# A change to a kernel

A Trainium2 kernel in raw Bass. Each change is traced through the code before it is run; then its result is given, and at the end why.

## The inputs

From the reference program:

~~~python
kernel_name = 'mk_prb_d2_jaxref_r8_7a3868'
~~~

The reference program's inputs, by name, type and shape:

~~~text
L0_attn_x: float32 [4, 512, 128]
L0_attn_w_qkv: float32 [128, 384]
L0_attn_w_out: float32 [128, 128]
L0_ffn_w_up: float32 [8, 512, 128]
L0_ffn_w_down: float32 [8, 128, 512]
L0_ffn_b_up: float32 [8, 512]
L0_ffn_b_down: float32 [8, 128]
L0_ffn_w_router: float32 [8, 128]
L1_attn_Wq: float32 [128, 128]
L1_attn_bq: float32 [128]
L1_attn_Wk: float32 [128, 128]
L1_attn_bk: float32 [128]
L1_attn_Wv: float32 [128, 128]
L1_attn_bv: float32 [128]
L1_attn_Wo: float32 [128, 128]
L1_attn_bo: float32 [128]
L1_ffn_w_gate: float32 [352, 128]
L1_ffn_w_up: float32 [352, 128]
L1_ffn_w_down: float32 [128, 352]
~~~

## The kernel

This version passes the check below. Parts that the changes do not touch are left out, as marked.

~~~python
from contextlib import ExitStack
import concourse.bass as bass
from concourse import mybir
ALU = mybir.AluOpType
ACT = mybir.ActivationFunctionType
AX_X = mybir.AxisListType.X
F32 = mybir.dt.float32
F32R = mybir.dt.float32r
BF16 = mybir.dt.bfloat16
U16 = mybir.dt.uint16
I32 = mybir.dt.int32
P = 128
B, T, D = 4, 512, 128
NT = B * T // P
TB = T // P
H, C = 16, 8
HG = 4
CH = H // HG
NCH = B * CH
E, U = 8, 512
UT = U // P
I = 352
IC = [P, P, I - 2 * P]
Q_STEPS = 15
QB = 16
WIN = 32
KP = 3
KR = KP * KP * C
KM = KR + KP
RING = 4
# ... lines 31 to 37 left out
STORED = {"q": 16 * KP, "k": 16}
# ... lines 39 to 46 left out
    fills = []
    wide = [P * (t + 1) for t in range(TB)]
# ... lines 49 to 59 left out
def kernel_body(nc, a, out):
    ctx = ExitStack()
    with ctx:
        def sb(name, shape, dt=F32):
            return ctx.enter_context(nc.sbuf_tensor(name, shape, dt))
        def sem(name):
            return ctx.enter_context(nc.semaphore(name))
        ps = [ctx.enter_context(nc.psum_tensor(f"bank{i}", [P, 512], F32)) for i in range(8)]
        NQ = TB * I
        q_rows = [nc.dram_tensor(f"q_rows{n}", [B, C, KP, H, T], BF16).ap() for n in range(2)]
        k_rows = [nc.dram_tensor(f"k_rows{n}", [B, KP, C, H, T], BF16).ap() for n in range(2)]
        x = sb("x", [P, NT, D])
        xn = sb("xn", [P, TB, D])
        xt = sb("xt", [P, T])
# ... lines 74 to 76 left out
        mv = sb("mv", [P, NT, 2])
        rs = sb("rs", [P, 5, NT])
        wqkv = [sb(f"wqkv{n}", [P, 3, D]) for n in range(2)]
        wqk_hi = [sb(f"wqk_hi{n}", [P, 2, D], F32R) for n in range(2)]
        wqk_lo = [sb(f"wqk_lo{n}", [P, 2, D], F32R) for n in range(2)]
# ... lines 82 to 84 left out
        wrt = sb("wrt", [P, E])
# ... lines 86 to 89 left out
        wdn = sb("wdn", [P, E * UT, D])
        zero = sb("zero", [P, HG * C])
        ident = sb("ident", [P, P])
        identb = sb("identb", [P, P], BF16)
        mask = [[sb("mask_q0", [P, P], BF16), sb("mask_k0", [P, P], BF16)],
                [sb("mask_q1", [P, P + WIN], BF16), sb("mask_k1", [P, P + WIN], BF16)]]
        parts = sb("parts", [P, 2, KP, T], BF16)
        pair = sb("pair", [P, 2, T])
        rest = po_sb = att_t = pair
        v_all = sb("v_all", [P, NT, D])
        logits = sb("logits", [P, NT, E])
        rank = sb("rank", [P, NT, E])
        top = sb("top", [P, 4, NT, E])
        tops = sb("tops", [P, 6, NT])
        gates = sb("gates", [P, NT, E])
        gates_t = xt[0:E]
        q_ring = sb("q_ring", [P, RING, HG, T], BF16)
        k_ring = sb("k_ring", [P, RING, HG, T], BF16)
# ... lines 108 to 120 left out
        def cut(at, n):
            return flat[:, at:at + n]
        own = cut(arena_own, 2 * PBANKS * 512 - arena_own)
        up_v, q_v = own[:, 0:NQ], own[:, NQ:2 * NQ]
        q_w = own[:, 2 * NQ:2 * NQ + NQ // 2].bitcast(BF16)
        q_c, q_t = (q_v.bitcast(BF16)[:, i * NQ:(i + 1) * NQ] for i in range(2))
# ... lines 127 to 140 stand in the diff
            return ps[3], ps[6], ps[7]
        wup = wdn[:].rearrange("p u d -> p (u d)")
        s_x = sem("s_x")
        WEIGHTS = ("wqkv0", "wrt", "wqkv1", "wo0", "wo1", "biases", "b_dn", "b_up", "wup", "wdn", "w_rows")
        s_w = {name: sem(f"s_{name}") for name in WEIGHTS}
        s_const = sem("s_const")
        s_chain = sem("s_chain")
        s_pool = sem("s_pool")
        S = {}
        def s(name, n=0):
            if (name, n) not in S:
                S[name, n] = sem(f"{name}_{n}")
            return S[name, n]
        layers = range(2)
# ... lines 155 to 161 stand in the diff
                s(name, n)
            for r in range(RING):
                s(f"qk_loaded{r}", n)
                s(f"m_loaded{r}", n)
        for name in ("gated", "up_mm", "gelued", "down_mm", "down_read", "gt_turned", "gt_moved", "exp2",
# ... lines 167 to 173 stand in the diff
        W1 = P + WIN
# ... lines 175 to 177 left out
        p2[1] = [Fill([(h, t, W1 * t, W1) for t in range(TB - 1)], (W1, 0, TB - 1, 1), []) for h in range(HG)]
# ... lines 179 to 183 left out
        def run_steps(eng, n, step, first=2):
# ... lines 185 to 196 left out
        def last_shares(n, it, k, half, share):
            at = 2 * (k + 2) + half
# ... lines 199 to 208 stand in the diff
            for e in range(E):
# ... lines 210 to 223 left out
        def wait(eng, sm, value):
            if not isinstance(value, int) or value > 0:
                eng.wait_ge(sm, value)
        block = ctx.enter_context(nc.Block())
        @block.sync
# ... lines 229 to 236 stand in the diff
            for name, dst, src in loads:
                sp.dma_start(dst, src).then_inc(s_w[name], 16)
            def load_rows():
                for g, name in enumerate(("w_gate", "w_up1")):
                    rows = wq_rows[:, 3 * P * g:3 * P * (g + 1)].rearrange("p (t d) -> p t d", d=P)
                    sp.dma_start(rows[:, 0:2], a[name][0:2 * P].rearrange("(t p) d -> p t d", p=P)
                                 ).then_inc(s_w["w_rows"], 16)
                    sp.dma_start(rows[0:IC[2], 2], a[name][2 * P:I]).then_inc(s_w["w_rows"], 16)
# ... lines 245 to 295 stand in the diff
                    load_rows()
            for b in range(B):
                sp.wait_ge(s("added", 1), b + 1)
                sp.dma_start(out[b].rearrange("(t p) d -> p t d", p=P),
                             x[:, TB * b:TB * (b + 1)]).then_inc(s("out_sent"), 16)
            sp.wait_ge(s("out_sent"), 16 * B)
        @block.gpsimd
        def _(pool):
            chain = [0]
            def link(ins):
                chain[0] += 1
                ins.then_inc(s_pool, 1)
                pool.wait_ge(s_pool, chain[0])
            def select(dst, op, fill, base, step, mult, width):
                link(pool.affine_select(out=dst, in_=dst, compare_op=op, fill=fill, base=base,
# ... lines 311 to 317 stand in the diff
                for m in mask[n]:
                    link(pool.memset(m[:], 0.0))
# ... lines 320 to 325 left out
            for e in range(E):
# ... lines 327 to 334 stand in the diff
            pool.wait_ge(s("wup_split"), 1)
            pool.tensor_tensor(wup_lo[:], wup, wup_hi[:].bitcast(F32), ALU.subtract).then_inc(s("wup_split"), 1)
            for n in layers:
                def step(it, k):
                    if alive(it, k, 0):
# ... lines 340 to 343 left out
                        hd = (k % CH) * HG * C
# ... lines 345 to 350 left out
                    if alive(it, k, 2):
# ... lines 352 to 358 left out
                        hi, mid, lo = (mxp[:, par, :, i, :] for i in range(KP))
# ... lines 360 to 362 left out
                        for i, (dst, in0, in1) in enumerate((
                                (m, z, mx[:, par]), (hi, m, z), (r1, m, hi), (mid, r1, z), (lo, r1, mid))):
                            wait(pool, sm, 5 * base + i)
                            pool.tensor_tensor(dst, in0, in1, ALU.subtract).then_inc(sm, 1)
                run_steps(pool, n, step)
                if n == 0:
                    pool.wait_ge(s("pv_done", 0), NCH)
                    for g in range(2):
# ... lines 371 to 395 stand in the diff
                        act.wait_ge(s("wq_turned"), i + 1)
                        act.activation(wq_t[:, i], bank[:, 0:I], ACT.Copy).then_inc(s("wq_moved"), 1)
                    act.wait_ge(s("wq_turned"), 3)
                    act.activation(wd_t[:, 0:2], ps[7][:, 0:2 * P].rearrange("p (c d) -> p c d", d=D),
                                   ACT.Copy).then_inc(s("wq_moved"), 1)
                    act.activation(wd_t[0:IC[2], 2], ps[7][0:IC[2], 2 * P:3 * P], ACT.Copy).then_inc(s("wq_moved"), 1)
            def move_hidden(b, j):
# ... lines 403 to 406 left out
                bank = (bank_a, bank_b)[j % 2 if bank_a is not bank_c else 1]
                act.activation(hq_t[j % 2][:, 0:2 * P], bank[:, 0:2 * P], ACT.Copy).then_inc(s("hq_moved"), 1)
                act.activation(hq_t[j % 2][0:IC[2], 2 * P:3 * P], bank[0:IC[2], 2 * P:3 * P],
# ... lines 410 to 416 stand in the diff
                if p == P_V:
                    act.wait_ge(s("v_mm", 1), b + 1)
                    act.activation(v_all[:, bass.ds(b * TB, TB)], bank_c[:].rearrange("p (t d) -> p t d", d=D),
                                   ACT.Copy).then_inc(s("v_done", 1), 1)
# ... lines 421 to 441 left out
            def attend(n):
                def step(it, k):
# ... lines 444 to 448 left out
                    for f in range(nf):
                        if alive(it, k, 0):
                            act.wait_ge(s("p2_filled", n), c * nf + f + 1)
                            w = p2[n][f].width
                            act.activation(probs[n][k % 2][:, f, 0:w], banks[(k * nf + f) % len(banks)][:, 0:w],
                                           ACT.Exp, scale=SCALE).then_inc(s("exped", n), 1)
                        if f == nf // 2:
                            last_shares(n, it, k, 0, batch_share)
                        if f == MOVE_AT[n] and alive(it, k, -1):
                            act.wait_ge(s("pv_done", n), c)
# ... lines 459 to 464 stand in the diff
                    if n == 0:
                        act.wait_ge(s("gt_turned"), b + 1)
                        wait(act, s("o_mm", n), b)
                        act.activation(gates_t, ps[3][0:E, :], ACT.Copy).then_inc(s("gt_moved"), 1)
                    act.wait_ge(s("a_turned", n), b + 1)
                    wait(act, s("o_mm", n), b - 1)
# ... lines 471 to 479 stand in the diff
            act.sem_inc(s("gelued"), UP_FREE)
# ... lines 481 to 492 left out
        def _(dve):
            chain = [0]
            def link(ins):
                chain[0] += 1
                ins.then_inc(s_chain, 1)
                dve.wait_ge(s_chain, chain[0])
            def first_stats():
# ... lines 500 to 513 left out
                link(dve.tensor_scalar(rs[:, 3], rs[:, 4], -0.5, 1.5, ALU.mult, ALU.add))
                link(dve.tensor_tensor(rs[:, 4], rs[:, 2], rs[:, 3], ALU.mult))
# ... lines 516 to 550 stand in the diff
                    done[0] += 1
# ... lines 552 to 577 left out
                assert done[0] == LN_STEPS
# ... lines 579 to 585 stand in the diff
                step(dve.scalar_tensor_tensor(rem, sc, -4.0, am, ALU.mult, ALU.add))
                step(dve.scalar_tensor_tensor(rem, sc, -2.0, rem, ALU.mult, ALU.add))
# ... lines 588 to 594 stand in the diff
                                       rem.unsqueeze(2).to_broadcast([P, nb, QB]), ALU.mult))
                step(dve.tensor_scalar(q_v[:, 0:ne], q_v[:, 0:ne], BELOW_ONE, None, ALU.mult))
# ... lines 597 to 603 stand in the diff
                step(dve.tensor_scalar(cc, cc, 1.0, 96.0, ALU.max, ALU.mult))
                step(dve.tensor_tensor(t, w, cc, ALU.add))
                step(dve.tensor_tensor(w, t, cc, ALU.subtract))
                step(dve.tensor_tensor(blocks(dst, nb), blocks(w, nb),
                                       sc.unsqueeze(2).to_broadcast([P, nb, QB]), ALU.mult))
            wq_steps = [0]
            def weights_share(p):
# ... lines 611 to 614 left out
                nb = (6 * P + I) // QB
# ... lines 616 to 629 stand in the diff
                    q_steps[0] += 1
                    ins.then_inc(s("quantized"), 1)
                    dve.wait_ge(s("quantized"), b * (2 * Q_STEPS) + q_steps[0])
                rows = xn[:].rearrange("p t d -> p (t d)")
# ... lines 634 to 643 stand in the diff
                    j = p - P_GATE[0]
                    dve.wait_ge(s("gate_mm"), TB * b + j + 1)
                    dve.tensor_copy(up_v[:, j * I:(j + 1) * I], bank_b[:, 0:I]).then_inc(s("up_moved"), 1)
                if p == P_SILU:
                    dve.wait_ge(s("silued"), b + 1)
                    dve.wait_ge(s("up_moved"), TB * (b + 1))
# ... lines 650 to 664 stand in the diff
                    dve.wait_ge(s("dn_mm"), TB * (b + 1))
                    xb = x[:, bass.ds(b * TB, TB)].rearrange("p t d -> p (t d)")
                    dve.tensor_tensor(xb, xb, bank_c[:], ALU.add).then_inc(s("ffn_added"), 1)
# ... lines 668 to 679 stand in the diff
                    link(dve.tensor_tensor(a1, src, wide(m), ALU.is_equal))
                    link(dve.tensor_tensor(a1, a1, rank[:], ALU.mult))
                    link(dve.tensor_reduce(r, a1, AX_X, ALU.max))
                    link(dve.tensor_tensor(one, a1, wide(r), ALU.is_equal))
# ... lines 684 to 689 stand in the diff
                link(dve.tensor_tensor(g2, ex, g1, ALU.mult))
                link(dve.tensor_tensor(o1, o1, wide(g1), ALU.mult))
                link(dve.tensor_tensor(o2, o2, wide(g2), ALU.mult))
                dve.tensor_tensor(gates[:], o1, o2, ALU.add).then_inc(s("gated"), 1)
            def attend(n):
                def step(it, k):
                    nf = len(p1[n])
                    c = it * RING + k
                    def reduce(f):
# ... lines 699 to 701 left out
                        bank = S1[((k + 2) * nf + f) % 2]
                        for i, (at, count, w, t, h) in enumerate(fill.reduces):
                            if n == 0:
                                dst = mx[:, k % 2, t, h:h + count]
                            else:
                                dst = mx[:, k % 2, t:t + count, h] if t else mx[:, k % 2, 0, :]
# ... lines 708 to 715 left out
                    for f in range(nf):
# ... lines 717 to 720 left out
                        if f == TURN_AT[n]:
                            if alive(it, k, 1):
                                dve.wait_ge(s("m_turned", n), c + 2)
                                wait_m_rows(n, it, k)
                                dve.tensor_copy(m_rows[:, (k + 1) % 2], MISCB[0:KP * HG, 0:T]
# ... lines 726 to 731 stand in the diff
                    par = k % 2
                    o = MISC[:].rearrange("p (t h r) -> p t h r", t=TB, h=HG)
                    wait(dve, s("normalised", n), 2 * c)
                    dve.reciprocal(rsum[:, par], o[:, :, :, C]).then_inc(s("normalised", n), 1)
                    dve.wait_ge(s("normalised", n), 2 * c + 1)
                    tile = (it + k // CH) * TB
                    hd = (k % CH) * HG * C
                    dst = att[:, bass.ds(tile, TB), hd:hd + HG * C].rearrange("p t (h c) -> p t h c", c=C)
# ... lines 740 to 742 left out
            def wait_m_rows(n, it, k):
# ... lines 744 to 747 left out
                dve.wait_ge(s(f"m_loaded{kk % RING}", n), 16 * (it + kk // RING + 1))
            def project(n):
                for b in range(B):
# ... lines 751 to 766 stand in the diff
            dve.sem_inc(s("down_read"), DOWN_FREE)
            dve.sem_inc(s("batch_free"), 1)
# ... lines 769 to 783 left out
        def _(pe):
# ... lines 785 to 791 stand in the diff
                if n == 1:
# ... lines 793 to 799 stand in the diff
                pe.wait_ge(s("xt_split", n), b * 2 + 2)
                hi, lo = (t[:, bass.ds(b * T, T)] for t in (xt_hi, xt_lo))
                if n == 1:
                    pe.matmul(bank[:], biases[:, i], ones[:], start=True, stop=False)
# ... lines 804 to 825 stand in the diff
                        for t, w in enumerate(IC):
                            ins = pe.transpose(bank[:, t * P:t * P + w],
# ... lines 828 to 833 left out
                if p == 2 * E:
# ... lines 835 to 841 stand in the diff
                for i, w in enumerate(IC):
# ... lines 843 to 845 left out
            def sum_hidden(b, j):
                pe.wait_ge(s("hq_moved"), 2 * (TB * b + j + 1))
                for i, w in enumerate(IC):
                    ins = pe.matmul(banks_of(b)[2][:, j * D:(j + 1) * D], hq_t[j % 2][0:w, i * P:(i + 1) * P], wd_t[0:w, i],
                                    start=(i == 0), stop=(i == 2))
# ... lines 851 to 857 stand in the diff
# ... lines 858 to 907 left out
            def attend(n):
# ... lines 909 to 952 left out
                def step(it, k):
                    c = it * RING + k
                    nf = len(p1[n])
# ... lines 956 to 961 stand in the diff
                        if alive(it, k, 0):
                            if f == 0:
                                pe.wait_ge(s(f"m_loaded{k % RING}", n), 16 * (it + k // RING + 1))
# ... lines 965 to 990 left out
            def project(n):
                pe.wait_ge(s("normalised", n), 2 * NCH)
                pe.wait_ge(s("exped", n), NCH * len(p2[n]))
                for b in range(B):
                    if n == 0:
                        wait(pe, s("gt_moved"), b)
                        if b == 0:
                            pe.wait_ge(s("gated"), 1)
                        for t in range(TB):
                            ins = pe.transpose(ps[3][0:E, t * P:(t + 1) * P], gates[:, TB * b + t], ident[:])
                        ins.then_inc(s("gt_turned"), 1)
                    wait(pe, s("a_moved", n), b - 1)
                    for t in range(TB):
                        ins = pe.transpose(ps[b % 2][:, t * P:(t + 1) * P], att[:, TB * b + t], ident[:])
                    ins.then_inc(s("a_turned", n), 1)
                    pe.wait_ge(s("a_moved", n), b + 1)
                    wait(pe, s("added", n), b - 1)
                    bank = ps[4 + b % 2]
                    if n == 0:
                        pe.wait_ge(s("gt_moved"), b + 1)
                    else:
                        pe.matmul(bank[:], ones[:, 0:P], biases[:, 3].unsqueeze(1).to_broadcast([1, TB, D]),
                                  start=True, stop=False, skip_group_check=True)
                    for t in range(TB):
                        o = bank[:, t * D:(t + 1) * D]
                        if n == 0:
                            pe.matmul(o, gates_t[:, t * P:(t + 1) * P], b_dn[:], start=(t == 0), stop=False,
                                      skip_group_check=True)
                        ins = pe.matmul(o, att_t[:, b % 2, t * P:(t + 1) * P], wo[n][:], start=False, stop=True,
                                        skip_group_check=True)
                    ins.then_inc(s("o_mm", n), 1)
            def experts():
# ... lines 1023 to 1025 left out
                def up(b, e):
                    for u in range(UT):
# ... lines 1028 to 1031 left out
                        hi, lo = (t[:, bass.ds(b * T, T)] for t in (xt_hi, xt_lo))
# ... lines 1033 to 1035 left out
                def down(b, e):
                    pe.wait_ge(s("gelued"), b * (E * UT) + (e + 1) * UT + UP_FREE)
                    pe.wait_ge(s("down_read"), (b * E + e - 1) * TB + DOWN_FREE)
                    for t in range(TB):
                        for u in range(UT):
                            ins = pe.matmul(ps[4 + e % 2][:, t * D:(t + 1) * D],
                                            arena[:, (e % 2) * UT + u, t * P:(t + 1) * P], wdn[:, e * UT + u],
# ... lines 1043 to 1062 stand in the diff
            project(1)
# ... lines 1064 to 1100 left out
~~~

## The check

Each version is built for the chip and then run in the instruction-level simulator with its race detector on. The run must end, and the outputs must be finite and agree with the reference within bounds. A version can fail by a data race, a semaphore race, a deadlock, NaN or inf, wrong values, a read of memory that it has not written, or a refusal by the build. The simulator fills memory that was never written with NaN and refuses most reads of bytes that still belong to an earlier tile.

## Change 1, to the kernel above

~~~diff
--- before.py
+++ after.py
@@ -127,14 +127,22 @@
         late_rest = own[:, 3 * NQ - NQ // 2:3 * NQ - NQ // 2 + 2 * T].rearrange("p (i t) -> p i t", t=T)
         hq_t = [up_v[:, i * 3 * P:(i + 1) * 3 * P] for i in range(2)]
         wq_rows = up_v[:, 0:6 * P + I]
-        def buffers(b):
-            place = q_ring[:].rearrange("p r h t -> p (r h t)").bitcast(F32)
+        xq_t = own[:, 3 * NQ - NQ // 2 + 2 * T:3 * NQ - NQ // 2 + 3 * T]
+        q_s = top[:].rearrange("p i t e -> p (i t e)")[:, 0:3 * NQ // QB]
+        def hidden_of(b):
             if isinstance(b, int) and b == B - 1:
-                place = wdn[:].rearrange("p u d -> p (u d)")
-            return (place[:, 0:NQ], place[:, NQ:2 * NQ], place[:, 2 * NQ:2 * NQ + 3 * NQ // QB],
-                    place[:, 2 * NQ + 3 * NQ // QB:2 * NQ + 3 * NQ // QB + T])
+                return wdn[:].rearrange("p u d -> p (u d)")[:, 0:NQ]
+            return q_ring[:, 2:4].rearrange("p r h t -> p (r h t)").bitcast(F32)[:, 0:NQ]
+        xns = [xn[:], cut(0, TB * D).rearrange("p (t d) -> p t d", d=D)]
+        xts = [xt[:], cut(TB * D, T)]
+        rests = [pair[:], cut(TB * D + T, 2 * T).rearrange("p (i t) -> p i t", t=T)]
+        parts2 = cut(TB * D + 3 * T, KP * T).bitcast(BF16).rearrange("p (i j t) -> p i j t", i=2, t=T)
+        def of(pairs, n, b):
+            return pairs[b % 2 if n == 0 else 0]
         def rest_of(n, b):
-            return late_rest if n == 1 and isinstance(b, int) and b == B - 1 else rest
+            return late_rest if n == 1 and isinstance(b, int) and b == B - 1 else of(rests, n, b)
+        def parts_of(n, b):
+            return of([parts[:], parts2], n, b)
         def banks_of(b):
             if isinstance(b, int) and b == B - 1:
                 return ps[4], ps[5], ps[4]
@@ -155,7 +163,7 @@
         for n in layers:
             for name in ("varied", "rooted", "rstd", "normed", "turned", "xt_done", "xt_split", "v_mm", "v_done",
                          "logit_mm", "logit_done", "q_mm", "k_mm", "hi_q", "hi_k", "r1_q", "r1_k", "mid_q", "mid_k",
-                         "lo_q", "lo_k", "q_stored", "k_stored",
+                         "lo_q", "lo_k", "q_stored", "k_stored", "q_storeda", "k_storeda", "q_storedb", "k_storedb",
                          "p1_filled", "p1_read", "part_read", "m_split", "m_turned", "m_moved", "p2_filled", "exped",
                          "v_ready", "pv_done", "po_moved", "o_turned", "normalised",
                          "a_turned", "a_moved", "o_mm", "added"):
@@ -167,7 +175,7 @@
                      "m2", "out_sent", "w_split", "wq_quant", "wq_turned", "wq_moved", "rank_set",
                      "quantized", "wup_split", "xq_turned", "xq_moved", "gate_mm", "gate_moved", "up_moved", "silued",
                      "hid_done", "hq_turned", "hq_moved", "dn_mm", "ffn_added", "batch_free", "ln_step",
-                     "w_pad"):
+                     "w_pad", "ident_set"):
             s(name)
         p1 = [causal_fills(True), None]
         p2 = [causal_fills(False), None]
@@ -199,10 +207,14 @@
             if n == 1 and isinstance(it, int) and it == 0 and at < len(HALVES):
                 for p in HALVES[at]:
                     share(LAST, p)
-        def over_batches(eng, body):
-            body(0)
-            with eng.Fori(1, B) as b:
-                body(b)
+        def first_layer_batches(turn, project, split):
+            for b in range(B + 2):
+                if b < B:
+                    turn(b)
+                if 0 <= b - 1 < B:
+                    project(b - 1)
+                if b >= 2:
+                    split(b - 2)
         P_TURN, P_V, P_XQ, P_GATE, P_SILU, P_Q, P_K, P_HQ, P_DN = 2, 3, 4, range(5, 5 + TB), 9, 9, 10, 14, 16
         def experts_of(up, down, share):
             up(0)
@@ -229,8 +241,8 @@
         def _(sp):
             sp.dma_start(x[:], a["x"].rearrange("b (t p) d -> p (b t) d", p=P)).then_inc(s_x, 16)
             loads = [
-                ("wqkv0", wqkv[0][:], a["w_qkv0"]), ("wrt", wrt[:], a["w_router"]), ("wqkv1", wqkv[1][:], a["w_qkv1"]),
-                ("wup", wup, a["w_up"]),
+                ("wqkv0", wqkv[0][:], a["w_qkv0"]), ("wrt", wrt[:], a["w_router"]), ("wup", wup, a["w_up"]),
+                ("wqkv1", wqkv[1][:], a["w_qkv1"]),
                 ("wo0", wo[0][:], a["w_out0"]), ("wo1", wo[1][:], a["w_out1"]), ("biases", biases[:], a["biases"]),
                 ("b_dn", b_dn[:], a["b_down"]), ("b_up", b_up[:], a["b_up"]),
             ]
@@ -245,51 +257,68 @@
                 sp.dma_start(wq_rows[:, 6 * P:6 * P + I], a["w_down1"]).then_inc(s_w["w_rows"], 16)
             def store_rows(n, b):
                 qb, kb = (rows[n][bass.ds(b, 1)].rearrange("b x y h t -> (b x) y h t") for rows in (q_rows, k_rows))
+                ab = "ab"[b % 2] if n == 0 else ""
                 for sm in "qk":
                     sp.wait_ge(s("lo_" + sm, n), b + 1)
                     sp.wait_ge(s("mid_" + sm, n), b + 1)
                     if sm == "q":
                         for p in range(KP):
-                            sp.dma_start(qb[:, p], parts[:, 0, p]).then_inc(s("q_stored", n), 16)
+                            sp.dma_start(qb[:, p], parts_of(n, b)[:, 0, p]).then_inc(s("q_stored" + ab, n), 16)
                     else:
-                        sp.dma_start(kb.rearrange("p c h t -> (c h) p t"), parts[:, 1]).then_inc(s("k_stored", n), 16)
+                        sp.dma_start(kb.rearrange("p c h t -> (c h) p t"), parts_of(n, b)[:, 1]).then_inc(s("k_stored" + ab, n), 16)
+            def stored(n, it, k, m):
+                if n == 1:
+                    sp.wait_ge(s(m + "_stored", 1), STORED[m] * (it + k // CH + 2))
+                elif isinstance(it, int) and it * RING + k == 0:
+                    sp.wait_ge(s(m + "_storeda", 0), STORED[m])
+                elif not isinstance(it, int) or it * RING + k >= CH:
+                    for ab in "ab":
+                        sp.wait_ge(s(m + "_stored" + ab, 0), STORED[m] * (B // 2))
+            def load(n, it, k):
+                r = k % RING
+                c = it * RING + k
+                fills = len(p2[n])
+                wait(sp, s("p2_filled", n), (c - RING + 1) * fills)
+                hd = (k % CH) * HG
+                batch = it + k // CH
+                qb, kb = (rows[n][bass.ds(batch, 1)].rearrange("b x y h t -> (b x y) h t")[:, hd:hd + HG]
+                          for rows in (q_rows, k_rows))
+                if n == 1 and isinstance(it, int) and it == 0 and k in (2, 3):
+                    sp.wait_ge(s("batch_free"), B)
+                stored(n, it, k, "q")
+                sp.dma_start(q_ring[0:KR, r], qb.unsqueeze(0).to_broadcast([KP, KP * C, HG, T])
+                             ).then_inc(s(f"qk_loaded{r}", n), 16)
+                stored(n, it, k, "k")
+                sp.dma_start(k_ring[0:KR, r], kb.unsqueeze(1).to_broadcast([KP * C, KP, HG, T])
+                             ).then_inc(s(f"qk_loaded{r}", n), 16)
             def attend(n):
-                def load(it, k):
-                    r = k % RING
-                    c = it * RING + k
-                    fills = len(p2[n])
-                    wait(sp, s("p2_filled", n), (c - RING + 1) * fills)
-                    hd = (k % CH) * HG
-                    batch = it + k // CH
-                    qb, kb = (rows[n][bass.ds(batch, 1)].rearrange("b x y h t -> (b x y) h t")[:, hd:hd + HG]
-                              for rows in (q_rows, k_rows))
-                    sp.wait_ge(s("q_stored", n), STORED["q"] * (batch + 2))
-                    sp.dma_start(q_ring[0:KR, r], qb.unsqueeze(0).to_broadcast([KP, KP * C, HG, T])
-                                 ).then_inc(s(f"qk_loaded{r}", n), 16)
-                    sp.wait_ge(s("k_stored", n), STORED["k"] * (batch + 2))
-                    sp.dma_start(k_ring[0:KR, r], kb.unsqueeze(1).to_broadcast([KP * C, KP, HG, T])
-                                 ).then_inc(s(f"qk_loaded{r}", n), 16)
                 def step(it, k):
                     if alive(it, k, 3):
-                        load(it, k + 3)
+                        load(n, it, k + 3)
                     if alive(it, k, 1):
                         c = it * RING + k + 1
                         r = (k + 1) % RING
                         sp.wait_ge(s("m_moved", n), c + 1)
                         sp.dma_start(q_ring[KR:KM, r], m_rows[:, (k + 1) % 2, :]).then_inc(s(f"m_loaded{r}", n), 16)
+                    if n == 0 and isinstance(it, int) and it == 0 and k == -1:
+                        sp.wait_ge(s("wup_split"), 2)
+                        sp.dma_start(wdn[:], a["w_down"]).then_inc(s_w["wdn"], 16)
                     last_shares(n, it, k, 1, lambda b, p: store_rows(1, b) if p == 14 else None)
-                load(0, 0)
                 run_steps(sp, n, step, first=1)
             for n in layers:
-                sp.sem_inc(s("q_stored", n), STORED["q"])
-                sp.sem_inc(s("k_stored", n), STORED["k"])
-                with sp.Fori(0, B - n) as b:
-                    store_rows(n, b)
+                if n == 1:
+                    sp.sem_inc(s("q_stored", n), STORED["q"])
+                    sp.sem_inc(s("k_stored", n), STORED["k"])
                 if n == 0:
-                    sp.wait_ge(s("wup_split"), 2)
-                    sp.dma_start(wdn[:], a["w_down"]).then_inc(s_w["wdn"], 16)
-                if n == 1:
-                    sp.wait_ge(s("batch_free"), B)
+                    for b in range(B):
+                        store_rows(0, b)
+                        if b == 1:
+                            sp.wait_ge(s_const, 1)
+                            load(0, 0, 0)
+                else:
+                    with sp.Fori(0, B - 1) as b:
+                        store_rows(1, b)
+                    load(1, 0, 0)
                 attend(n)
                 if n == 0:
                     sp.wait_ge(s("pv_done", 0), NCH)
@@ -311,7 +340,7 @@
                                         pattern=[[step, width]], channel_multiplier=mult))
             link(pool.memset(ident[:], 0.0))
             select(ident[:], ALU.not_equal, 1.0, 0, -1, 1, P)
-            link(pool.tensor_copy(identb[:], ident[:]))
+            pool.tensor_copy(identb[:], ident[:]).then_inc(s("ident_set"), 1)
             link(pool.memset(ones[:], 1.0))
             link(pool.memset(zero[:], 0.0))
             for n in layers:
@@ -327,8 +356,7 @@
                 link(pool.memset(rank[:, :, e:e + 1], float(E - e)))
             link(pool.memset(v_aug[:], 0.0))
             link(pool.memset(v_aug[:, :, :, :, C:C + 1], 1.0))
-            link(pool.memset(q_ring[:], 0.0))
-            pool.memset(k_ring[:], 1.0).then_inc(s_const, 1)
+            pool.memset(k_ring[64:KM], 1.0).then_inc(s_const, 1)
             pool.wait_ge(s_const, 1)
             pool.wait_ge(s_w["wup"], 16)
             pool.tensor_copy(wup_hi[:], wup).then_inc(s("wup_split"), 1)
@@ -371,25 +399,31 @@
                         pool.memset(wq_rows[IC[2]:P, 3 * P * g + 2 * P:3 * P * (g + 1)], 0.0).then_inc(s("w_pad"), 1)
         @block.scalar
         def _(act):
-            def prep(b):
-                wait(act, s("xt_split", 0), b * 2)
-                wait(act, s("v_mm", 0), b)
+            def turned_rows(b):
+                wait(act, s("xt_split", 0), 2 * (b - 1))
+                wait(act, s("logit_mm"), b - 1)
+                wait(act, s("v_mm", 0), b - 1)
                 act.wait_ge(s("turned", 0), b + 1)
-                act.activation(xt[:], ps[0][:], ACT.Copy).then_inc(s("xt_done", 0), 1)
+                act.activation(xts[b % 2], ps[b % 2][:], ACT.Copy).then_inc(s("xt_done", 0), 1)
+            def values_out(b):
                 act.wait_ge(s("v_mm", 0), b + 1)
-                act.activation(v_all[:, bass.ds(b * TB, TB)], ps[1][:].rearrange("p (t d) -> p t d", d=D),
+                act.activation(v_all[:, b * TB:(b + 1) * TB], ps[2][:].rearrange("p (t d) -> p t d", d=D),
                                ACT.Copy).then_inc(s("v_done", 0), 1)
+            def parts_out(b):
                 for i, m in enumerate("qk"):
-                    high(0, b, i, m, ps[2 + i])
+                    high(0, b, i, m, ps[3 + 2 * i + b % 2])
                 for i, m in enumerate("qk"):
                     middle(0, b, i, m)
             def high(n, b, i, m, bank):
                 act.wait_ge(s(m + "_mm", n), b + 1)
-                act.wait_ge(s(m + "_stored", n), STORED[m] * (b + 1))
-                act.activation(parts[:, i, 0], bank[:], ACT.Copy).then_inc(s("hi_" + m, n), 1)
+                if n == 1:
+                    act.wait_ge(s(m + "_stored", n), STORED[m] * (b + 1))
+                else:
+                    wait(act, s(m + "_stored" + "ab"[b % 2], n), STORED[m] * (b // 2))
+                act.activation(parts_of(n, b)[:, i, 0], bank[:], ACT.Copy).then_inc(s("hi_" + m, n), 1)
             def middle(n, b, i, m):
                 act.wait_ge(s("r1_" + m, n), b + 1)
-                act.activation(parts[:, i, 1], rest_of(n, b)[:, i], ACT.Copy).then_inc(s("mid_" + m, n), 1)
+                act.activation(parts_of(n, b)[:, i, 1], rest_of(n, b)[:, i], ACT.Copy).then_inc(s("mid_" + m, n), 1)
             def weights_share(p):
                 if p == 5:
                     for i, bank in enumerate((ps[3], ps[6])):
@@ -410,7 +444,7 @@
                                ACT.Copy).then_inc(s("hq_moved"), 1)
             def batch_share(b, p):
                 bank_a, bank_b, bank_c = banks_of(b)
-                hid, _, _, xq_t = buffers(b)
+                hid = hidden_of(b)
                 if p == P_TURN:
                     act.wait_ge(s("turned", 1), b + 1)
                     act.activation(xt[:], bank_b[:], ACT.Copy).then_inc(s("xt_done", 1), 1)
@@ -459,6 +493,9 @@
                             wait(act, s("o_turned", n), c - 2)
                             act.activation(po_sb[:, (k - 1) % 2], PO[:], ACT.Copy).then_inc(s("po_moved", n), 1)
                     last_shares(n, it, k, 1, batch_share)
+                    if n == 0 and isinstance(it, int) and it == 0 and k == 0:
+                        act.wait_ge(s("m2"), 1)
+                        act.activation(tops[:, 2], tops[:, 2], ACT.Exp).then_inc(s("exp2"), 1)
                 run_steps(act, n, step)
             def project(n):
                 for b in range(B):
@@ -471,9 +508,10 @@
                     act.activation(att_t[:, b % 2], ps[b % 2][:], ACT.Copy).then_inc(s("a_moved", n), 1)
             act.wait_ge(s("varied"), 1)
             act.activation(rs[:, 1], rs[:, 0], ACT.Sqrt).then_inc(s("rooted"), 1)
-            over_batches(act, prep)
-            act.wait_ge(s("m2"), 1)
-            act.activation(tops[:, 2], tops[:, 2], ACT.Exp).then_inc(s("exp2"), 1)
+            first_layer_batches(turned_rows, values_out, parts_out)
+            for m in "qk":
+                for ab in "ab":
+                    act.wait_ge(s(m + "_stored" + ab, 0), STORED[m] * (B // 2))
             attend(0)
             project(0)
             act.wait_ge(s_w["b_up"], 16)
@@ -516,35 +554,35 @@
             def split_turned(n, b):
                 hi, lo = (t[:, bass.ds(b * T, T)] for t in (xt_hi, xt_lo))
                 dve.wait_ge(s("xt_done", n), b + 1)
-                dve.tensor_copy(hi, xt[:]).then_inc(s("xt_split", n), 1)
+                dve.tensor_copy(hi, of(xts, n, b)).then_inc(s("xt_split", n), 1)
                 dve.wait_ge(s("xt_split", n), b * 2 + 1)
-                dve.tensor_tensor(lo, xt[:], hi.bitcast(F32), ALU.subtract).then_inc(s("xt_split", n), 1)
+                dve.tensor_tensor(lo, of(xts, n, b), hi.bitcast(F32), ALU.subtract).then_inc(s("xt_split", n), 1)
             def leave_high(n, b, i, m, bank):
                 dve.wait_ge(s("hi_" + m, n), b + 1)
-                dve.tensor_tensor(rest_of(n, b)[:, i], bank[:], parts[:, i, 0], ALU.subtract).then_inc(s("r1_" + m, n), 1)
+                dve.tensor_tensor(rest_of(n, b)[:, i], bank[:], parts_of(n, b)[:, i, 0], ALU.subtract).then_inc(s("r1_" + m, n), 1)
             def leave_middle(n, b, i, m):
                 dve.wait_ge(s("mid_" + m, n), b + 1)
-                dve.tensor_tensor(parts[:, i, 2], rest_of(n, b)[:, i], parts[:, i, 1],
+                dve.tensor_tensor(parts_of(n, b)[:, i, 2], rest_of(n, b)[:, i], parts_of(n, b)[:, i, 1],
                                   ALU.subtract).then_inc(s("lo_" + m, n), 1)
-            def prep(b):
-                wait(dve, s("turned", 0), b)
+            def normed_rows(b):
+                wait(dve, s("turned", 0), b - 1)
                 for j in range(TB):
-                    dve.tensor_scalar(xn[:, j], x[:, bass.ds(b * TB + j, 1)].rearrange("p a d -> p (a d)"),
-                                      mv[:, bass.ds(b * TB + j, 1), 0:1].rearrange("p a d -> p (a d)"),
-                                      rs[:, 4, bass.ds(b * TB + j, 1)],
+                    t = b * TB + j
+                    dve.tensor_scalar(xns[b % 2][:, j], x[:, t], mv[:, t, 0:1], rs[:, 4, t:t + 1],
                                       ALU.subtract, ALU.mult).then_inc(s("normed", 0), 1)
-                wait(dve, s("k_mm", 0), b)
-                split_turned(0, b)
-                dve.wait_ge(s("logit_mm"), b + 1)
-                dve.tensor_copy(logits[:, bass.ds(b * TB, TB)],
-                                ps[4][:, 0:TB * E].rearrange("p (t e) -> p t e", e=E)
-                                ).then_inc(s("logit_done"), 1)
+            def leave_parts(b):
                 for i, m in enumerate("qk"):
-                    wait(dve, s("mid_" + m, 0), b)
-                    wait(dve, s("lo_" + m, 0), b)
-                    leave_high(0, b, i, m, ps[2 + i])
+                    wait(dve, s("mid_" + m, 0), b - 1)
+                    wait(dve, s("lo_" + m, 0), b - 1)
+                    leave_high(0, b, i, m, ps[3 + 2 * i + b % 2])
                 for i, m in enumerate("qk"):
                     leave_middle(0, b, i, m)
+            def split_weights(n):
+                dve.wait_ge(s_w[f"wqkv{n}"], 16)
+                dve.tensor_copy(wqk_hi[n][:], wqkv[n][:, 0:2]).then_inc(s("w_split"), 1)
+                dve.wait_ge(s("w_split"), 2 * n + 1)
+                dve.tensor_tensor(wqk_lo[n][:], wqkv[n][:, 0:2], wqk_hi[n][:].bitcast(F32),
+                                  ALU.subtract).then_inc(s("w_split"), 1)
             def normalise(b):
                 done = [0]
                 def step(ins, more=False):
@@ -579,7 +617,7 @@
                 dve.wait_ge(s("normed", 1), TB * (b + 1))
             def blocks(t, nb):
                 return t[:, 0:nb * QB].rearrange("p (b k) -> p b k", k=QB)
-            def block_scales(src, nb, q_s, step):
+            def block_scales(src, nb, step):
                 am, sc, rem = (q_s[:, i * (NQ // QB):i * (NQ // QB) + nb] for i in range(3))
                 step(dve.tensor_reduce(am, blocks(src, nb), AX_X, ALU.max, apply_absolute_value=True))
                 step(dve.tensor_scalar(sc, am, SIXTH, None, ALU.mult))
@@ -588,7 +626,7 @@
                 step(dve.scalar_tensor_tensor(sc, rem, SIXTH, sc, ALU.mult, ALU.add))
                 step(dve.tensor_scalar(sc, sc, 1e-12, None, ALU.max))
                 step(dve.reciprocal(rem, sc))
-            def grid_cells(src, nb, q_s, step):
+            def grid_cells(src, nb, step):
                 ne = nb * QB
                 rem = q_s[:, 2 * (NQ // QB):2 * (NQ // QB) + nb]
                 step(dve.tensor_tensor(blocks(q_v, nb), blocks(src, nb),
@@ -597,7 +635,7 @@
                 upper = q_v[:, 0:ne].bitcast(U16).rearrange("p (e two) -> p e two", two=2)[:, :, 1]
                 step(dve.tensor_scalar(q_w[:, 0:ne].bitcast(U16), upper, 0xFFE0, 0x0010,
                                        ALU.bitwise_and, ALU.bitwise_or))
-            def grid_values(dst, nb, q_s, step):
+            def grid_values(dst, nb, step):
                 sc = q_s[:, NQ // QB:NQ // QB + nb]
                 w, cc, t = (z[:, 0:nb * QB] for z in (q_w, q_c, q_t))
                 step(dve.tensor_scalar(cc.bitcast(U16), w.bitcast(U16), 0x7F80, None, ALU.bitwise_and))
@@ -616,14 +654,14 @@
                 if p == 0:
                     dve.wait_ge(s_w["w_rows"], 16 * 5)
                     dve.wait_ge(s("w_pad"), 2)
-                    block_scales(wq_rows, nb, buffers(None)[2], step)
+                    block_scales(wq_rows, nb, step)
                 if p == 1:
-                    grid_cells(wq_rows, nb, buffers(None)[2], step)
+                    grid_cells(wq_rows, nb, step)
                 if p == 2:
-                    grid_values(buffers(None)[1], nb, buffers(None)[2], step)
+                    grid_values(hidden_of(0), nb, step)
             def batch_share(b, p):
                 bank_a, bank_b, bank_c = banks_of(b)
-                hid, q_out, q_s, _ = buffers(b)
+                hid = q_out = hidden_of(b)
                 if p == 0:
                     q_steps[0] = 0
                 def step(ins):
@@ -634,10 +672,10 @@
                 if p == P_TURN - 2:
                     normalise(b)
                 if p == P_TURN - 1:
-                    block_scales(rows, TB * D // QB, q_s, step)
-                    grid_cells(rows, TB * D // QB, q_s, step)
+                    block_scales(rows, TB * D // QB, step)
+                    grid_cells(rows, TB * D // QB, step)
                 if p == P_TURN:
-                    grid_values(q_out, TB * D // QB, q_s, step)
+                    grid_values(q_out, TB * D // QB, step)
                 if p == P_V:
                     split_turned(1, b)
                 if p in P_GATE:
@@ -650,15 +688,15 @@
                     dve.tensor_tensor(hid, hid, up_v, ALU.mult).then_inc(s("hid_done"), 1)
                     dve.wait_ge(s("hid_done"), b + 1)
                 if p == P_K:
-                    block_scales(hid, NQ // QB, q_s, step)
+                    block_scales(hid, NQ // QB, step)
                     leave_high(1, b, 0, "q", bank_a)
                     leave_high(1, b, 1, "k", bank_b)
                 if p == P_K + 1:
-                    grid_cells(hid, NQ // QB, q_s, step)
+                    grid_cells(hid, NQ // QB, step)
                     leave_middle(1, b, 0, "q")
                     leave_middle(1, b, 1, "k")
                 if p == P_K + 2:
-                    grid_values(q_out, NQ // QB, q_s, step)
+                    grid_values(q_out, NQ // QB, step)
                     assert q_steps[0] == 2 * Q_STEPS
                 if p == (P_DN if bank_a is not bank_c else P_HQ + TB):
                     dve.wait_ge(s("v_done", 1), b + 1)
@@ -668,12 +706,12 @@
                     dve.wait_ge(s("ffn_added"), b + 1)
                     dve.sem_inc(s("batch_free"), 1)
             q_steps = [0]
-            def gate():
+            def largest_two():
                 a1, a2, o1, o2 = (top[:, i] for i in range(4))
                 m1, m2, ex, g1, g2, r = (tops[:, i] for i in range(6))
                 def wide(t):
                     return t.unsqueeze(2).to_broadcast([P, NT, E])
-                dve.wait_ge(s("logit_done"), B)
+                dve.wait_ge(s("logit_done"), 1)
                 dve.wait_ge(s_const, 1)
                 for m, src, one in ((m1, logits[:], o1), (m2, a2, o2)):
                     link(dve.tensor_reduce(m, src, AX_X, ALU.max))
@@ -684,6 +722,11 @@
                     if one is o1:
                         link(dve.scalar_tensor_tensor(a2, o1, -3e38, logits[:], ALU.mult, ALU.add))
                 dve.tensor_tensor(ex, m2, m1, ALU.subtract).then_inc(s("m2"), 1)
+            def gate():
+                _, _, o1, o2 = (top[:, i] for i in range(4))
+                _, _, ex, g1, g2, r = (tops[:, i] for i in range(6))
+                def wide(t):
+                    return t.unsqueeze(2).to_broadcast([P, NT, E])
                 dve.wait_ge(s("exp2"), 1)
                 link(dve.tensor_scalar(r, ex, 1.0, None, ALU.add))
                 link(dve.reciprocal(g1, r))
@@ -726,6 +769,8 @@
                                                 ).then_inc(s("m_moved", n), 1)
                             last_shares(n, it, k, 0, batch_share)
                     last_shares(n, it, k, 1, batch_share)
+                    if n == 0 and isinstance(it, int) and it == 0 and k in (0, 1):
+                        (largest_two, gate)[k]()
                 def normalise_heads(it, k):
                     c = it * RING + k
                     dve.wait_ge(s("o_turned", n), c + 1)
@@ -751,16 +796,14 @@
                     dve.wait_ge(s("o_mm", n), b + 1)
                     xb = x[:, TB * b:TB * (b + 1)].rearrange("p t d -> p (t d)")
                     dve.tensor_tensor(xb, xb, ps[4 + b % 2][:], ALU.add).then_inc(s("added", n), 1)
-            for n in layers:
-                dve.wait_ge(s_w[f"wqkv{n}"], 16)
-                dve.tensor_copy(wqk_hi[n][:], wqkv[n][:, 0:2]).then_inc(s("w_split"), 1)
-                dve.wait_ge(s("w_split"), 2 * n + 1)
-                dve.tensor_tensor(wqk_lo[n][:], wqkv[n][:, 0:2], wqk_hi[n][:].bitcast(F32),
-                                  ALU.subtract).then_inc(s("w_split"), 1)
             dve.wait_ge(s_x, 16)
             first_stats()
-            over_batches(dve, prep)
-            gate()
+            split_weights(0)
+            first_layer_batches(normed_rows, lambda b: split_turned(0, b), leave_parts)
+            dve.wait_ge(s("logit_mm"), B)
+            dve.tensor_copy(logits[:], ps[7][:, 0:NT * E].rearrange("p (t e) -> p t e", e=E)
+                            ).then_inc(s("logit_done"), 1)
+            split_weights(1)
             attend(0)
             project(0)
             dve.wait_ge(s("added", 0), B)
@@ -785,7 +828,7 @@
             def turn_rows(n, b, bank):
                 pe.wait_ge(s("normed", n), TB * (b + 1))
                 for j in range(TB):
-                    ins = pe.transpose(bank[:, j * P:(j + 1) * P], xn[:, j], ident[:])
+                    ins = pe.transpose(bank[:, j * P:(j + 1) * P], of(xns, n, b)[:, j], ident[:])
                 ins.then_inc(s("turned", n), 1)
             def project_v(n, b, bank):
                 pe.wait_ge(s("xt_done", n), b + 1)
@@ -793,7 +836,7 @@
                     pe.matmul(bank[:], ones[:, 0:P], biases[:, 2].unsqueeze(1).to_broadcast([1, TB, D]),
                               start=True, stop=False, skip_group_check=True)
                 for j in range(TB):
-                    ins = pe.matmul(bank[:, j * D:(j + 1) * D], xt[:, j * P:(j + 1) * P], wqkv[n][:, 2],
+                    ins = pe.matmul(bank[:, j * D:(j + 1) * D], of(xts, n, b)[:, j * P:(j + 1) * P], wqkv[n][:, 2],
                                     start=(n == 0), stop=True, skip_group_check=True)
                 ins.then_inc(s("v_mm", n), 1)
             def project_qk(n, b, i, m, bank):
@@ -804,22 +847,23 @@
                 pe.matmul(bank[:], wqk_hi[n][:, i], hi, start=(n == 0), stop=False)
                 pe.matmul(bank[:], wqk_hi[n][:, i], lo, start=False, stop=False)
                 pe.matmul(bank[:], wqk_lo[n][:, i], hi, start=False, stop=True).then_inc(s(m + "_mm", n), 1)
-            def prep(b):
-                wait(pe, s("xt_done", 0), b)
-                turn_rows(0, b, ps[0])
+            def turned_rows(b):
+                wait(pe, s("xt_done", 0), b - 1)
+                turn_rows(0, b, ps[b % 2])
+            def projected(b):
                 pe.wait_ge(s("xt_done", 0), b + 1)
-                wait(pe, s("logit_done"), b)
                 for j in range(TB):
-                    ins = pe.matmul(ps[4][:, j * E:(j + 1) * E], xt[:, j * P:(j + 1) * P], wrt[:],
+                    t = b * TB + j
+                    ins = pe.matmul(ps[7][:, t * E:(t + 1) * E], xts[b % 2][:, j * P:(j + 1) * P], wrt[:],
                                     start=True, stop=True)
                 ins.then_inc(s("logit_mm"), 1)
                 wait(pe, s("v_done", 0), b)
-                project_v(0, b, ps[1])
+                project_v(0, b, ps[2])
                 for i, m in enumerate("qk"):
-                    wait(pe, s("r1_" + m, 0), b)
-                    project_qk(0, b, i, m, ps[2 + i])
+                    wait(pe, s("r1_" + m, 0), b - 1)
+                    project_qk(0, b, i, m, ps[3 + 2 * i + b % 2])
             def weights_share(p):
-                q_out = buffers(None)[1]
+                q_out = hidden_of(0)
                 if p == 4:
                     pe.wait_ge(s("wq_quant"), Q_STEPS)
                     for i, bank in enumerate((ps[3], ps[6])):
@@ -835,7 +879,7 @@
                     pe.wait_ge(s("wq_moved"), 4)
             def turn_hidden(b, j):
                 bank_a, bank_b, bank_c = banks_of(b)
-                q_out = buffers(b)[1]
+                q_out = hidden_of(b)
                 apart = bank_a is not bank_c
                 if j >= 1 + apart:
                     pe.wait_ge(s("hq_moved"), 2 * (TB * b + j - apart))
@@ -851,7 +895,7 @@
                 ins.then_inc(s("dn_mm"), 1)
             def batch_share(b, p):
                 bank_a, bank_b, bank_c = banks_of(b)
-                _, q_out, _, xq_t = buffers(b)
+                q_out = hidden_of(b)
                 if p == P_TURN:
                     pe.wait_ge(s("batch_free"), b + 1)
                     turn_rows(1, b, bank_b)
@@ -956,6 +1000,9 @@
                     if alive(it, k, 2):
                         r = (k + 2) % RING
                         pe.wait_ge(s(f"qk_loaded{r}", n), 32 * (it + (k + 2) // RING + 1))
+                    if n == 0 and isinstance(it, int) and it == 0 and k == -1:
+                        for name in ("logit_done", "v_done", "r1_q", "r1_k"):
+                            pe.wait_ge(s(name, 0), 1 if name == "logit_done" else B)
                     for f in range(nf):
                         if alive(it, k, 2):
                             by_query(it, k + 2, f)
@@ -1043,20 +1090,20 @@
                                             start=(u == 0), stop=(u == UT - 1))
                     ins.then_inc(s("down_mm"), 1)
                 all_experts(pe, up, down, weights_share, batch_share)
+            pe.wait_ge(s("ident_set"), 1)
+            pe.wait_ge(s_w["wqkv0"], 16)
+            pe.wait_ge(s_w["wrt"], 16)
+            pe.wait_ge(s("w_split"), 2)
+            first_layer_batches(turned_rows, projected, lambda b: None)
             pe.wait_ge(s_const, 1)
-            pe.wait_ge(s_w["wqkv0"], 16)
-            pe.wait_ge(s_w["wqkv1"], 16)
-            pe.wait_ge(s_w["wrt"], 16)
-            pe.wait_ge(s("w_split"), 4)
-            over_batches(pe, prep)
-            pe.wait_ge(s("lo_q", 0), B)
-            pe.wait_ge(s("lo_k", 0), B)
-            pe.wait_ge(s("logit_done"), B)
+            pe.wait_ge(s("xt_done", 0), B)
             for name in ("wo0", "wo1", "biases", "b_dn"):
                 pe.wait_ge(s_w[name], 16)
             attend(0)
             project(0)
             pe.wait_ge(s("wup_split"), 2)
+            pe.wait_ge(s("w_split"), 4)
+            pe.wait_ge(s_w["wqkv1"], 16)
             experts()
             pe.wait_ge(s("batch_free"), B)
             attend(1)
~~~

### Trace

1. Hunks in order.
   - Buffers: `buffers(b)` becomes `hidden_of(b)` (q_ring slots 2 and 3, or wdn). `q_s` moves into top and `xq_t` into own. Second copies of xn, xt, rest and parts go into the arena at 0.
   - Semaphores: `q_storeda/b`, `k_storeda/b` and `ident_set` are added.
   - `over_batches` becomes an unrolled, skewed `first_layer_batches`.
   - SP: load order, stores by parity, `stored`, `load`, wdn load at k == -1, early `load(1, 0, 0)`, `batch_free` wait at k 2 and 3.
   - Pool: identb copy increments `ident_set`. The q_ring memset goes and k_ring is set only on rows 64:75.
   - ACT: three stages, waits on all stores, exp2 inside attend(0).
   - DVE: three stages, one logits copy, `largest_two` and `gate` inside attend(0), `split_weights`, in-place quantisation.
   - PE: banks 0/1 turn, 2 V, 3/4 q, 5/6 k, 7 logits. Waits are moved.

2. Turn stage. PE `wait(pe, s("xt_done", 0), b - 1)` then writes ps[b % 2]. For b=2 it needs xt_done 1, so bank 0 has been copied. For b=3 it needs 2. DVE writes xns[b % 2] after turned b-1: b=2 needs batch 0 transposed. ACT writes xts[b % 2] after xt_split 2(b-1), logit_mm b-1 and v_mm b-1. For b=2 these are 2, 1 and 1, covering every reader of xts[0]. Closed for b=3 with 4, 2, 2.

3. Project stage. V uses one bank, with `wait(pe, s("v_done", 0), b)`: batch 1 needs v_done 1. For q, batch 2 writes ps[3] again and waits r1_q 1. r1 of batch 0 is the last read of that bank, after hi_q. k uses ps[5] likewise.
   Logits fill ps[7] at columns t*8, up to 16*8 = 128. Each matmul has start=True. The Trainium skill on PSUM says such a start clears bits and not data, and no logit group accumulates over several matmuls, so earlier columns survive. DVE reads the bank only after logit_mm B.

4. Can the skew lock up? PE trip b: turned(b), projected(b-1). DVE trip b: normed(b), split(b-1), leave_parts(b-2). ACT trip b: copy(b), V(b-1), parts(b-2).
   For trip 3, PE projected(2) needs r1 1, from DVE trip 2, which needs q_mm 1 (PE trip 1). DVE split(2) needs xt_done 3, from ACT trip 3's predecessor, trip 2. ACT parts(1) needs q_mm 2, PE trip 2. In trips 4 and 5 only later stages remain. Each need points to an earlier trip or an earlier line; no cycle.

5. Parts and stores. ACT high(2) waits `STORED[m] * (b // 2)` = 48 on q_storeda and 16 on k_storeda, so both parts[0] users are out. SP issues batch 2 only after lo_q 3, which follows that wait. SP's own wait for storeda 48 in `load(0, 0, 0)` stands before store 2 in its queue, so only batch 0's three DMAs can meet it. The later waits ask 2*STORED on each parity, the full total. The skill on DMA warns about partial counts across DMAs sharing a semaphore. Here every wait asks for the whole sum issued to that point. Closed.
   Rests: DVE waits mid b-1 and lo b-1, so batch b-2's rest has been read.

6. Arena copies: 512 + 512 + 1024 + 1536 = 3584 words. parts2 is 1536 words = 3072 bf16 = 2*3*512. ACT's probs writes in attend(0) could land there. Before attend(0), ACT waits for both parities of q and k stores in full. A store follows lo, which follows r1, q_mm, and on PE the V and logit matmuls; the skill on TensorE states that matmuls complete in order. All readers of xns[1], xts[1], rests[1] and parts2 are behind. The arena's layout is left out, so any other tenant is not visible.

7. Memset removal. Do matmuls read unset q_ring rows? Rows 0:72 are loaded and 72:75 are m rows from m_loaded. Score matmul lines are left out. In the old version q_ring was overwritten on all 128 partitions by `hid`, while k_ring rows above 75 stayed 1.0, and layer 1 passed. So no matmul uses rows 75 and up. Rows 72:75 hold stale m values on ring reuse, so the first score pass cannot use them either. k_ring[64:75] starts at 64, and rows 64:72 are overwritten by a load that waits s_const. Rows 72:75 keep 1.0. Closed.

8. Ident. The memset and select are linked, then identb increments `ident_set`; PE waits it before transposing. `ones`, masks and v_aug come before s_const, and PE waits s_const before attend(0). wqkv0, wrt and w_split 2 are waited; w_split 4 and wqkv1 before experts.

9. Attention entry on PE. It waits xt_done B, freeing banks 0 and 1, then step k=-2 fills S1. The lines naming S1, MISC and PO are left out. At k == -1, logit_done 1, v_done B and r1 B free banks 7, 2 and 3..6. Only `by_query` is shown at k=-2, and S1 has two banks, which fits 0 and 1, though it is not proved by print.

10. Top-two. DVE runs `largest_two` at the end of step 0, ACT waits m2 at the end of its step 0, and DVE's gate waits exp2 at the end of step 1. ACT's wait comes after its step 0 work, so DVE step 0 is not blocked. Does (it 0 as int, k 0 and 1) get emitted for layer 0? run_steps is left out. `wait(act, s("o_turned", n), c - 2)` would be negative in a register at it=0, which suggests a Python first trip. logit_done is 1 in both waiters, matching the single copy. PE needs `gated` only in project(0).

11. wdn load at k == -1 waits wup_split 2, so Pool has finished with wup. Pool needs only the wup DMA. The DMA overwrites wdn well before experts. No cycle.

12. Expert phase. hid and q_out now share 1408 words; two slots hold 2*4*512 bf16 = 2048 words. Weights use 70*16 = 1120. xq quantised in hid is turned by PE before the gate matmuls, whose results are what ACT then moves over hid. hid is quantised through q_w, so source and destination never mix. Batch b+1 overwrites it after dn_mm, i.e. after the hidden transposes. q_s takes 264 of top's 512 words, and gate finished before. xq_t is own 4544..5056, beyond late_rest at 3520..4544; the end of own is left out.

13. `load(1, 0, 0)` and the next load write slots 0 and 1 before batch_free. Hidden data is only in slots 2 and 3, and loads 2 and 3 wait batch_free B = 1 + 3, reached after batch 2. Layer 0 readers are behind pv_done NCH. DRAM rows: stored asks STORED*2, the preset plus batch 0. Closed.

14. Semaphores grow by nine: about 104 per-layer plus some sixty others, under the skill's 256 on the core, of which some are reserved.

15. No fault found. The riskiest new access is ACT's write of probs over the arena copies of batch 3, closed by `act.wait_ge(s(m + "_stored" + ab, 0), STORED[m] * (B // 2))`. Remaining doubt lies in the arena layout, S1's banks and run_steps. The forecast is a pass.

Verdict before the run: it passes the check (chance of passing: 78 in 100).

### Result

The version passed the check.

## Why change 1 passed

A near version failed with a data race:

~~~text
RaceCondition: Single-core race (core 0)
WRITE(k_ring) without proper synchronization with prior op WRITE(k_ring) which is Pool instruction #31, but this WRITE is only synchronized with Pool instructions through #8. The current op is SDMA packets on HWDGE queue of SP (qSPDynamicHW) engines 0,1,2,3,4,5,6,7,8,9,10,11 (#19 on engine 0).
Prior Instruction I-451 :  PL Memset wait:S[s_pool]>=24 out=[dt.bfloat16@k_ring_set+524288:[[8192, 11], [1, 8192]]] mode=Const constant=16256  update:S[s_const]++1
[cut]
~~~

From that version to this one:

~~~diff
--- before.py
+++ after.py
@@ -314,4 +314,5 @@
                         store_rows(0, b)
                         if b == 1:
+                            sp.wait_ge(s_const, 1)
                             load(0, 0, 0)
                 else:
~~~

The easiest place to break was the early `load(0, 0, 0)`. In the kernel before the change, SP waited for `wup_split` 2 before its first ring load. Pool only reaches those increments after `pool.wait_ge(s_const, 1)`, so the k_ring memset was ordered before the DMA. The change issues the first load right after batch 1's stores and moves the `wup_split` wait to k == -1 of `attend`, behind that load.

Pool's new `pool.memset(k_ring[64:KM], 1.0)` covers partitions 64 to 74 (KM = 75). The load writes `k_ring[0:KR, r]`, partitions 0 to 71. They share partitions 64 to 71. `sp.wait_ge(s_const, 1)`, just before the load, orders the two, because the memset itself increments `s_const`.

The near version lacks only that line. Its message names memset I-451, 11 partitions from offset 524288 = 64 * 8192, updating `s_const`, against an SP queue write of k_ring. Engines 0 to 11 match the Trainium skill's DMA rule: 12 is the largest number up to 16 that divides both the 72 partitions and the 24 DRAM rows of this load. The waits on `lo_` and `mid_` carry order only through Pool instruction #8, while the memset is #31. The rule, from the message, is that a DMA's write of bytes that another engine's instruction wrote needs proper synchronization with that instruction.

The trace in hindsight. The forecast was right. Step 7 closed the deciding pair: "rows 64:72 are overwritten by a load that waits s_const". Step 15 nevertheless called the arena copies the riskiest access, and the near run does not touch those.

Step 14 is false in "some sixty others": the printed names give 15 + 32 = 47, so with 104 the total is 151, still under the 256 on the core, of which some are reserved.

Steps 6, 9, 10 and 12 leaned on left-out lines: the arena layout and end of `own`, the banks of S1, and run_steps. Step 7 inferred the matmul rows from the older version. The pass settles these for the simulator; it settles nothing about the chip.

To carry over. When a load is moved ahead of a wait that also ordered it behind a setup memset, compare the partitions of memset and load, and find a wait on the memset's own semaphore, or another wait that covers the memset, before the load.
